# A change to a kernel

A Trainium2 kernel in Tile. Each change is traced through the code before it is run; then its result is given, and at the end why.

## The inputs

From the reference program:

~~~python
kernel_name = 'mk_perceiver_d2_seqx_r4_8e91da'
~~~

The reference program's inputs, by name, type and shape:

~~~text
x: float32 [32, 64, 256]
ctx_1024: float32 [32, 1601, 256]
mask_BxS2_ik0: int32 [32, 1601]
L0_xattn_wq: float32 [256, 256]
L0_xattn_bq: float32 [256]
L0_xattn_wk: float32 [256, 256]
L0_xattn_bk: float32 [256]
L0_xattn_wv: float32 [256, 256]
L0_xattn_bv: float32 [256]
L0_xattn_wo: float32 [256, 256]
L0_xattn_bo: float32 [256]
L0_attn_basis_q: float32 [32, 256]
L0_attn_phase_q: float32 [256, 32]
L0_attn_amp_q: float32 [256, 32]
L0_attn_basis_k: float32 [32, 256]
L0_attn_phase_k: float32 [256, 32]
L0_attn_amp_k: float32 [256, 32]
L0_attn_basis_v: float32 [32, 256]
L0_attn_phase_v: float32 [256, 32]
L0_attn_amp_v: float32 [256, 32]
L0_attn_basis_o: float32 [32, 256]
L0_attn_phase_o: float32 [256, 32]
L0_attn_amp_o: float32 [256, 32]
L0_ffn_Wg: float32 [256, 1]
L0_ffn_Wq: float32 [256, 256]
L0_ffn_Wk: float32 [256, 256]
L0_ffn_Wv: float32 [256, 256]
L0_ffn_Wo: float32 [256, 256]
L1_xattn_q_w: float32 [256, 256]
L1_xattn_q_b: float32 [256]
L1_xattn_k_w: float32 [256, 256]
L1_xattn_k_b: float32 [256]
L1_xattn_v_w: float32 [256, 256]
L1_xattn_v_b: float32 [256]
L1_attn_ln_gamma: float32 [256]
L1_attn_ln_beta: float32 [256]
L1_attn_w_qkv: float32 [256, 3072]
L1_attn_w_out: float32 [1024, 256]
L1_attn_log_temp: float32 [1]
L1_ffn_Wq: float32 [256, 512]
L1_ffn_bq: float32 [512]
L1_ffn_bn_gamma: float32 [64]
L1_ffn_bn_beta: float32 [64]
L1_ffn_sub_key0: float32 [32, 32]
L1_ffn_sub_key1: float32 [32, 32]
L1_ffn_expert_down: float32 [256, 256]
L1_ffn_expert_up: float32 [256, 256]
~~~

## The kernel

This version passes the check below. Parts that the changes do not touch are left out, as marked.

~~~python
# ... lines 1 to 4 stand in the diff
from concourse import bass_isa, mybir
from concourse._compat import with_exitstack
from concourse.masks import make_identity
F32 = mybir.dt.float32
F32R = mybir.dt.float32r
BF16 = mybir.dt.bfloat16
I32 = mybir.dt.int32
AF = mybir.ActivationFunctionType
# ... lines 13 to 15 left out
DRAM = bass.MemoryType.DRAM
P = 128
NB, NQ, D = 32, 64, 256
NT = NB * NQ // P
NTOK = NB * NQ
NG = NB // 4
NK = 1601
NCH = (NK + P - 1) // P
NKP = NCH * P
NKE = 1608
# ... lines 26 to 35 stand in the diff
NEG = -1.0e30
def drain(steps):
    while True:
        try:
# ... lines 40 to 42 left out
class Kernel:
    def __init__(self, ctx, tc, ins, out):
        self.tc, self.nc, self.ins, self.out = tc, tc.nc, ins, out
        self.flip = 0
        nc = self.nc
        self.const = ctx.enter_context(tc.tile_pool(name="const", bufs=1))
# ... lines 49 to 51 left out
        self.identb = self.const.tile([P, P], BF16, tag="identb", name="identb")
        nc.vector.tensor_copy(self.identb, self.ident)
        self.mhalf = self.const.tile([P, 16], F32, tag="mhalf", name="mhalf")
        nc.gpsimd.memset(self.mhalf, -0.5)
        self.sc = ctx.enter_context(tc.tile_pool(name="sa1_sc", bufs=1))
        keep = ctx.enter_context(tc.tile_pool(name="keep", bufs=1, space=DRAM))
# ... lines 58 to 61 left out
    def evac(self, dst, src):
        self.flip ^= 1
        if self.flip:
            self.nc.scalar.copy(dst, src)
# ... lines 66 to 71 left out
        with self.nc.allow_non_contiguous_dma(reason="a bias, once"):
# ... lines 73 to 82 left out
    def load_weight_T(self, pool, ps, name):
        raw = pool.tile([P, 2, D], F32, tag="wraw", name=f"raw_{name}", bufs=2)
# ... lines 85 to 87 left out
            tp = ps.tile([P, 512], F32, tag="mm", name=f"tp_{name}_{ic}")
# ... lines 89 to 94 left out
    def inv_sqrt(self, pool, var, eps, name):
        nc = self.nc
        shape = list(var.shape)
# ... lines 98 to 116 left out
    def layernorm_T(self, pool, ps, dst, name):
        nc = self.nc
        mv, rstd = self.norm_stats(pool, self.X, name)
        for g in range(4):
            xn = pool.tile([P, 4, D], F32, tag="ln_xn", name=f"{name}_xn{g}", bufs=2)
            for i in range(4):
                t = 4 * g + i
                nc.vector.tensor_scalar(
                    xn[:, i, :], self.X[:, t, :], mv[:, t, 0:1], rstd[:, t : t + 1],
                    ALU.subtract, ALU.mult,
                )
            for cc in range(2):
                tp = ps.tile([P, 512], F32, tag="mm", name=f"{name}_tp{g}_{cc}")
# ... lines 130 to 134 left out
    def project(self, ps, w, xT, col, n, name):
        t = ps.tile([P, 512], F32, tag="mm", name=name)
        for cc in range(2):
            self.nc.tensor.matmul(
                t[:, :n], w[:, cc, col : col + P], xT[:, cc, :], start=(cc == 0), stop=(cc == 1)
            )
        return t
    def power(self, pool, v, name):
        nc = self.nc
        shape = list(v.shape)
        y = pool.tile(shape, F32, tag="rq_y", name=f"{name}_y")
        t = pool.tile(shape, F32, tag="rq_t", name=f"{name}_t")
        nc.gpsimd.tensor_tensor(y, v, self.mhalf[:, : shape[1]], ALU.pow)
        nc.gpsimd.tensor_tensor(t, y, y, ALU.mult)
        nc.gpsimd.tensor_tensor(t, t, v, ALU.mult)
        nc.gpsimd.tensor_scalar(t, t, -0.5, 1.5, ALU.mult, ALU.add)
        nc.gpsimd.tensor_tensor(y, y, t, ALU.mult)
        return y
    def rsqrt(self, pool, var, eps, name):
# ... lines 154 to 165 stand in the diff
        shape = list(ph.shape)
        c1 = 6.28125
        c2 = float.fromhex("0x1.fb5p-10")
        c3 = 2.0 * math.pi - c1 - c2
        n = pool.tile(shape, F32, tag=tags[0], name=f"{name}_n")
        r = pool.tile(shape, F32, tag=tags[1], name=f"{name}_r")
        nc.vector.tensor_scalar(n, ph, 1.0 / (2.0 * math.pi), MAGIC, ALU.mult, ALU.add)
        nc.vector.tensor_scalar(n, n, MAGIC, None, ALU.subtract)
# ... lines 174 to 179 left out
    WNAMES = (
# ... lines 181 to 183 left out
    def load_x(self, t, n):
        xin = self.ins["x"].rearrange("b q d -> (b q) d").rearrange("(t p) d -> p t d", p=P)
        self.nc.sync.dma_start(self.X[:, t : t + n, :], xin[:, t : t + n, :])
    def biases(self, wp, n, which):
        b = self.WNAMES[n][3]
        got = []
        for x in which:
# ... lines 191 to 196 stand in the diff
    def stream_setup(self, wp, bg, bank):
# ... lines 198 to 211 stand in the diff
            self.load_natural(ph[:, :, sl], ins[f"L0_attn_phase_{x}"])
            self.load_natural(am[:, :, sl], ins[f"L0_attn_amp_{x}"])
            nc.sync.dma_start(bas[sl], ins[f"L0_attn_basis_{x}"])
            yield
        self.wff = [self.load_weight(wp, f"L0_ffn_W{x}") for x in "qkvo"]
        self.wg = self.load_cols(wp, ins["L0_ffn_Wg"].rearrange("n o -> (n o)"), 2, "wg")
        self.own = wp.tile([P, 4], F32, tag="own", name="own")
# ... lines 219 to 223 left out
        self.blk = wp.tile([P, P], F32, tag="blk", name="blk")
        nc.gpsimd.memset(self.blk, 0.0)
        for h in (slice(0, 64), slice(64, P)):
            nc.gpsimd.memset(self.blk[h, h], 1.0)
        self.blkb = wp.tile([P, P], BF16, tag="blkb", name="blkb")
        nc.vector.tensor_copy(self.blkb, self.blk)
        yield
        self.eye = wp.tile([P, NQ], BF16, tag="eye", name="eye")
        nc.vector.tensor_tensor(self.eye, self.ident[:, :64], self.ident[:, 64:], ALU.add)
        tri = bg.tile([P, P], F32, tag="oT", name="tri")
# ... lines 234 to 238 left out
        self.tri = wp.tile([P, NQ], BF16, tag="tri", name="tri64")
        for h in (slice(0, 64), slice(64, P)):
# ... lines 241 to 250 left out
        tp = bank("set_wt")
# ... lines 252 to 255 left out
        tp = bank("set_wo")
# ... lines 257 to 263 left out
        tp = bank("set_bt")
# ... lines 265 to 313 left out
            t = bg.tile([P, D], F32, tag="sp", name=f"sa1_{x}_t")
# ... lines 315 to 331 left out
    def weight_max(self, bg, which, got):
        nc = self.nc
        for i, (src, _) in enumerate(self.weight_pieces(which)):
            shape = [P] + list(src.shape)[1:]
            w = bg.tile(shape, F32, tag="sp", name=f"{which}_a{i}")
# ... lines 337 to 344 left out
    def weight_grid(self, which, got, bank):
        part = self.part_max(self.sc, got, f"{which}_am")
# ... lines 347 to 352 left out
    def weight_round(self, bg, which):
        nc = self.nc
        for i, (src, dst) in enumerate(self.weight_pieces(which)):
            shape = [P] + list(src.shape)[1:]
            w = bg.tile(shape, F32, tag="sp", name=f"{which}_b{i}")
# ... lines 358 to 369 left out
    def twice_normed(self, small, bg, t):
        nc = self.nc
        h = bg.tile([P, D], F32, tag="sp", name=f"sa1_h{t}")
        for i, src in enumerate((self.X[:, t, :], h)):
# ... lines 374 to 376 left out
            nc.vector.bn_stats(st[:, 0, :], src)
# ... lines 378 to 381 left out
            nc.vector.tensor_scalar(h, src, mv[:, 0, 0:1], rstd, ALU.subtract, ALU.mult)
# ... lines 383 to 394 left out
    def stream(self):
        nc, tc, ins = self.nc, self.tc, self.ins
        with ExitStack() as ctx:
            def pool(tag, bufs=1, **kw):
                return ctx.enter_context(tc.tile_pool(name=f"st_{tag}", bufs=bufs, **kw))
            wp = pool("wp")
            dram = pool("dram", space=DRAM)
            inp = pool("in", 2)
            kq = pool("kq")
            kp_ = pool("kst")
            vp_ = pool("v")
            pt = pool("pt", 3)
# ... lines 407 to 413 stand in the diff
            ps_a = pool("psa", 1, space=PSUM)
            ctx.enter_context(tc.manual_schedule())
            self.rows = dram.tile([NB, NKP], BF16, tag="rows", name="rows")
            self.wscale = {}
            acc = ps_a.tile([P, 8, NQ], F32, tag="acc", name="acc")
# ... lines 419 to 426 stand in the diff
                return ps_m.tile([P, 512], F32, tag="mm", name=name)
            def normed(g, name):
                x = self.X[:, 2 * g : 2 * g + 2, :]
                st = small.tile([P, 2, 6], F32, tag="st", name=f"{name}_st{g}")
# ... lines 431 to 438 left out
                for t in range(2):
                    nc.vector.tensor_scalar(
                        xn[:, t, :], x[:, t, :], mv[:, t, 0:1], rstd[:, t : t + 1],
                        ALU.subtract, ALU.mult,
                    )
                yield
                tp = bank(f"{name}_xt{g}")
# ... lines 446 to 451 left out
                xT = bg.tile([P, 2, 2 * P], F32, tag="xT", name=f"{name}_xT{g}")
                nc.scalar.copy(xT, tp.rearrange("p (c n) -> p c n", c=2))
                yield
                return xT
            def project(dst, w, xT, name):
                t = bank(name).rearrange("p (c n) -> p c n", c=2)
                for oc in range(2):
                    for cc in range(2):
                        nc.tensor.matmul(
                            t[:, oc, :], w[:, cc, oc * P : (oc + 1) * P], xT[:, cc, :],
# ... lines 462 to 465 left out
            def queries(n, g):
                name = f"xa{n}"
                if g == 0 and n == 1:
                    self.load_natural(self.wq, ins[self.WNAMES[n][0]])
                xT = yield from normed(g, name)
                qp = project(None, self.wq, xT, f"{name}_qp{g}")
# ... lines 472 to 480 left out
                nc.gpsimd.tensor_tensor(qf, qf, qs[:, 0], ALU.subtract)
                yield
                nc.vector.tensor_copy(qs[:, 1], qf)
                nc.gpsimd.tensor_tensor(qs[:, 2], qf, qs[:, 1], ALU.subtract)
# ... lines 485 to 487 left out
                qd = dq.tile([3, D, 2 * P], BF16, tag="qd", name=f"{name}_qd{g}")
                nc.sync.dma_start(qd.rearrange("s (c p) n -> p s c n", p=P), qs)
                waiting[0] = True
# ... lines 491 to 508 stand in the diff
                        tp[:, 4 * q4 : 4 * q4 + 4, :].rearrange("p h d -> p (h d)"),
                        raw[:, 2 * q4 : 2 * q4 + 2, :].rearrange("p b q -> p (b q)"), self.ident,
# ... lines 511 to 533 stand in the diff
            def finish(n, t):
                name = f"xa{n}_{t}"
                raw = bg.tile([P, 8, NQ], F32, tag="fraw", name=f"{name}_raw")
                nc.scalar.copy(raw, acc)
                yield
                yield
                o = yield from heads_out(raw, name, raw[:, :4])
                nc.vector.tensor_tensor(o, o, self.bv[n], ALU.add)
# ... lines 542 to 546 left out
                oT = yield from flipped(o, name, raw[:, 4:])
                ao = bank(f"{name}_ao")
                for c in range(2):
                    nc.tensor.matmul(
                        ao[:, :D], oT[:, c, :], self.wo[:, c, :], start=(c == 0), stop=(c == 1)
                    )
                nc.vector.tensor_tensor(o, ao[:, :D], self.bo, ALU.add)
                nc.vector.tensor_tensor(x, x, o, ALU.add)
                yield
            def attention(g, name, qT, kT, mask, out):
# ... lines 557 to 569 left out
                for t in range(2):
# ... lines 571 to 573 left out
                    for s in range(2):
                        sp = bank(f"{name}_s{g}_{t}_{s}").rearrange(
# ... lines 576 to 593 left out
                        sp = sp.rearrange("p c h k -> p (c h) k")
                        mx = small.tile([P, 8], F32, tag="mx8", name=f"{name}_mx{g}_{t}_{s}")
                        nc.vector.tensor_reduce(mx, sp, AX.X, ALU.max)
                        nc.vector.tensor_tensor(
                            e[:, s], sp, mx.unsqueeze(2).to_broadcast([P, 8, NQ]), ALU.subtract
# ... lines 599 to 603 left out
                    for s in range(2):
                        tp = bank(f"{name}_tp{g}_{t}_{s}").rearrange("p (a n) -> p a n", n=P)
# ... lines 606 to 611 left out
                        nc.scalar.copy(pT[:, 4 * s : 4 * s + 4, :], tp)
                        yield
                    av = bank(f"{name}_av{g}_{t}").rearrange("p (s q) -> p s q", q=NQ)
                    for b in range(2):
                        for q4 in range(4):
                            for hh in range(4):
                                j = hh % 2
                                r = slice(64 * j, 64 * j + 64)
                                pp = 4 * (q4 % 2 ^ b) + 2 * (q4 // 2) + hh // 2
                                nc.tensor.matmul(
                                    av[32 * hh : 32 * hh + 32, 2 * q4 + b, :],
                                    self.v2[r, 2 * t + b, (4 * q4 + hh) // 2, :],
                                    pT[r, pp, 64 * b : 64 * b + 64], start=True, stop=True,
                                )
# ... lines 626 to 633 stand in the diff
                nc_ = len(w)
                for b in range(4):
                    for j in range(2):
                        for cc in range(nc_):
                            nc.tensor.matmul(
                                vp[64 * j : 64 * j + 64, b, :],
                                xT[cc][:, b * NQ : (b + 1) * NQ],
# ... lines 641 to 643 left out
                nc.scalar.copy(
                    self.v2[:, :, :, :16], vp.rearrange("p b (a d) -> p b a d", d=16)
                )
            def self0(g):
                xT = yield from normed(g, "sa0")
                rp = bank(f"sa0_rp{g}")
                for cc in range(2):
                    nc.tensor.matmul(
                        rp[: 3 * NH, : 2 * P], self.basT[:, cc, : 3 * NH], xT[:, cc, :],
                        start=(cc == 0), stop=(cc == 1),
                    )
                rT = bg.tile([3 * NH, 2 * P], F32, tag="oT", name=f"sa0_rT{g}")
                nc.scalar.copy(rT, rp[: 3 * NH, : 2 * P])
                yield
                qp = bank(f"sa0_qp{g}").rearrange("p (c n) -> p c n", c=2)
                for c in range(2):
                    nc.tensor.matmul(
                        qp[:, c, :], self.wT[:NH, c * P : (c + 1) * P], rT[:NH],
# ... lines 662 to 677 left out
                def out(t, oT):
                    rp = bank(f"sa0_ro{g}_{t}")
# ... lines 680 to 693 left out
            def ffn0(g):
                xT = yield from normed(g, "ff0")
# ... lines 696 to 702 left out
                def two(tag):
# ... lines 704 to 788 left out
            def load(i, raw=None):
                if raw is None:
                    raw = inp.tile([P, 2, KG], F32, tag="raw", name=f"raw{i}", bufs=3)
# ... lines 792 to 799 left out
            def split(i):
                raw, n = raws.pop(i), 2 * width(i)
                hi = inp.tile([P, 2, KG], F32R, tag="chi", name=f"chi{i}", bufs=3)
                lo = inp.tile([P, 2, KG], F32R, tag="clo", name=f"clo{i}", bufs=3)
# ... lines 804 to 808 left out
            kds, vs, ksts, cuts, loads, due = {}, {}, {}, [], [], []
# ... lines 810 to 819 left out
            def tick(b=-1):
                if b < 0:
                    due[:], rest = loads[:], due[:]
                    del loads[:]
                    for one in rest:
                        one()
                left = 2
                for one in list(cuts):
                    work = one[1] == "work"
                    if one[0] > b and work:
                        if left == 0:
                            continue
                        left -= 1
                    while True:
                        one[1] = next(one[2], None)
                        if one[1] is None:
                            cuts.remove(one)
                        if one[1] is None or one[0] > b:
# ... lines 838 to 840 left out
            def parted(i, x, quick):
# ... lines 842 to 846 left out
                nc.scalar.copy(ks[:, 0, :, :m], x)
                eng.tensor_tensor(x, x, ks[:, 0, :, :m], ALU.subtract)
                eng.tensor_tensor(ks[:, 2, :, :m], x, upper(x), ALU.subtract)
                if not quick:
                    yield "wait"
                    yield "work"
                nc.scalar.copy(ks[:, 1, :, :m], upper(x))
# ... lines 854 to 860 stand in the diff
                p, tag, k = (inp, "raw", 3) if n else (bg, ("kz", "kT")[x - 1], 1)
                raw = p.tile([P, 2, D], F32, tag=tag, name=f"wraw{n}_{x}", bufs=k)
# ... lines 863 to 869 stand in the diff
                parts = {0: split(0)}
                wk, wv = cut(wraw.pop(), 0, 1), None
                turn = len(seq) // 2
                def keys(i):
                    m = 2 * width(i)
# ... lines 875 to 882 stand in the diff
                    for oc in range(2):
                        j = 0
                        for w, x in ((0, hi), (1, hi), (0, lo)):
                            for cc in range(2):
# ... lines 887 to 891 left out
                    for oc in range(2):
                        nc.vector.tensor_scalar(
                            r[:, oc, :m], kp[:, oc, :m], self.bk[n][:, oc : oc + 1], None,
# ... lines 895 to 897 left out
                    cuts.append([seq[i][0][0], next(steps), steps, i])
                    return 12 * m
                def values(i):
                    hi, lo = parts.pop(i)
# ... lines 902 to 905 left out
                    for j, (b, c) in enumerate(seq[i]):
                        vs[b, c] = v[:, j]
                    vp = bank(f"vp{i}").rearrange("p (i d) -> p i d", i=2)
                    for i1 in range(2):
                        o = slice(i1 * w_, (i1 + 1) * w_)
                        j = 0
                        for cc in range(2):
                            for x, w in ((hi, 0), (hi, 1), (lo, 0)):
# ... lines 914 to 918 left out
                    nc.scalar.copy(
# ... lines 920 to 922 left out
                def fetched(i):
                    if i < len(seq) and i not in raws and i not in parts:
                        raws[i] = None
                        loads.append(lambda: loaded(i))
                def loaded(i):
                    through(NEVER, i - 1 if i == turn + 2 else i - 3)
                    raws[i] = load(i)
                def through(b, i):
                    for one in [x for x in cuts if x[0] == b and x[3] <= i]:
                        for _ in one[2]:
                            pass
                        cuts.remove(one)
                def second(x):
# ... lines 936 to 941 stand in the diff
                parts[1] = split(1)
                two = []
                for i in range(len(seq)):
                    through(NEVER, i)
                    for b in range(2 * NB):
                        through(b, i - 3)
                    yield keys(i)
                    if i + 2 < len(seq):
                        cuts.append([NEVER, "work", halved(i + 2), i + 2])
                    if i == 0:
                        wv = cut(wraw.pop(), 0, 2)
                    if i == turn - 2:
                        loads.append(lambda: second(1))
                    elif i == turn - 1:
                        wk = cut(two[0], 1, 1)
                        loads.append(lambda: second(2))
                        fetched(i + 3)
                    elif i == turn:
                        wv = cut(two[1], 1, 2)
                        fetched(i + 3)
                        fetched(i + 4)
                    elif i < 2 or i > 5:
# ... lines 964 to 966 left out
            def fetch(u):
                b, q4 = divmod(u, 4)
                while keyed.get(b, 0) < NCH:
                    made[0] += next(proj)
# ... lines 971 to 993 stand in the diff
                ksts[u] = k
            def tokens(u):
                b, q4 = divmod(u, 4)
                return qsts[b // 4], 4 * q4, slice((b % 4) * NQ, (b % 4 + 1) * NQ)
            def maxima(u):
                q, h0, tok = tokens(u)
                k = ksts[u]
                mx = small.tile([P, 2, 4], F32, tag="mx", name=f"mx{u}")
                for g, (k0, n) in enumerate(NATGROUPS):
                    sp = [bank(f"sp{u}_{a}_{g}") for a in range(2)]
                    for a in range(2):
                        r = slice(64 * a, 64 * a + 64)
# ... lines 1006 to 1012 stand in the diff
                            mx[:, a, g : g + 1], sp[a][:, :n], AX.X, ALU.max
                        )
                    if g < 3:
                        yield
                neg = small.tile([P, 2], F32, tag="neg", name=f"neg{u}")
                nc.vector.tensor_reduce(neg, mx, AX.X, ALU.max, negate=True)
                mm = small.tile([P, 2, 2], BF16, tag="mm", name=f"mm{u}")
# ... lines 1020 to 1035 stand in the diff
                k = ksts[u]
                two = min(2, NCH - 2 * i)
                m = min(P, NK - 2 * i * P)
                sp = ps_t.tile([P, 2, 4, NQ], F32, tag="tp", name=f"tp{u}_{i}")
                for c in range(two):
# ... lines 1041 to 1047 stand in the diff
                nc.scalar.activation(e[:m, :two], sp[:m, :two], AF.Exp)
                return e
            def weighted(u, i, e):
                b, q4 = divmod(u, 4)
                slot = 2 * q4 + b % 2
                for c in range(2 * i, min(2 * i + 2, NCH)):
                    m = min(P, NK - c * P)
                    for h in range(4):
                        nc.tensor.matmul(
                            acc[32 * h : 32 * h + 17, slot, :], vs[b, c][:m, 4 * q4 + h, :],
                            e[:m, c - 2 * i, h, :], start=(c == 0), stop=(c == NCH - 1),
                        )
            NU = 2 * NB * 4
            proj = projections()
            made = [0]
            def keys_values(target, slack=0.0):
                while made[0] < target * PER_BATCH and (
                    banks[0] < 2 or made[0] < (target - slack) * PER_BATCH
                ):
                    got = next(proj, None)
                    if got is None:
                        return
                    made[0] += got
            ends, spare, groups, current = [], [], [], []
            def prepare():
                for which, n in (("L1_attn_w_qkv", 24), ("L1_attn_w_out", 8)):
                    got = self.sc.tile([P, n], F32, tag=f"wm{n}", name=f"{which}_m")
                    yield from self.weight_max(bg, which, got)
                    yield from self.weight_grid(which, got, bank)
                    yield from self.weight_round(bg, which)
                yield from self.temperature()
            def end_step():
                for queue in (ends, spare):
                    while queue:
                        n, t, steps = queue[0]
                        if next(steps, True) is None:
                            return
                        queue.pop(0)
                        if n == 1:
                            spare.append((2, t, self.twice_normed(small, bg, t)))
                        elif n == 0 and t % 2 == 1:
                            g = t // 2
                            groups.append((128 + 16 * g - 2, self0(g)))
                            groups.append((128 + 16 * g - 1, ffn0(g)))
            def group_step():
                while current or groups:
                    if not current:
                        groups.sort(key=lambda x: x[0])
                        current.append(groups.pop(0)[1])
                    if next(current[0], True) is None:
                        return
                    current.pop()
            raws = {0: load(0)}
            wraw = [weight(0, 1)]
            self.bk = self.biases(wp, 0, "k")
            raws[1] = load(1)
            wraw.insert(0, weight(0, 2))
            self.load_x(0, 2)
# ... lines 1106 to 1132 stand in the diff
                    made[0] += next(proj)
                    tick()
            banks_made(1)
            for _ in range(2):
# ... lines 1137 to 1141 left out
            assert waiting[0]
# ... lines 1143 to 1149 left out
            for i, _ in enumerate(maxima(0)):
                if i < 4:
                    banks_made(1)
            groups.append((15, self.stream_setup(wp, bg, bank)))
            late = []
            for u in range(NU):
# ... lines 1156 to 1161 stand in the diff
                    groups.append((u + 15, queries(*divmod((u + 15) // 16, NG))))
                if u + 2 < NU and u + 2 not in ksts:
                    fetch(u + 2)
                nat = maxima(u + 1) if u + 1 < NU else iter(())
                for i, js in enumerate(((0, 1, 2), (3, 4), (5, 6))):
                    for _ in range((2, 2, 0)[i]):
                        next(nat, None)
                    for done in late:
                        weighted(*done)
                        if done[1] == 6 and done[0] % 8 == 7:
                            n, t = divmod(done[0] // 8, NT)
                            ends.append((n, t, finish(n, t)))
                            next(ends[-1][2])
# ... lines 1175 to 1195 left out
    def part_max(self, pool, cols, name):
        part = pool.tile([P, 1], F32, tag="am_part", name=f"{name}_part")
        self.nc.vector.tensor_reduce(part, cols, AX.X, ALU.max)
        return part
    def spread_max(self, pool, part, name, bank):
        got = pool.tile([P, 1], F32, tag=name, name=name)
        tp = bank(f"{name}_all")[:, :P]
        self.nc.tensor.matmul(tp, part.to_broadcast([P, P]), self.ident, start=True, stop=True)
# ... lines 1204 to 1234 left out
    def exact_exp(self, pool, x, name):
# ... lines 1236 to 1240 left out
        hi = 0.693359375
# ... lines 1242 to 1255 left out
    def l1_self(self, one, qk):
        nc, tc, sc = self.nc, self.tc, self.sc
        temp = self.temp
        with ExitStack() as ctx:
            keep = ctx.enter_context(tc.tile_pool(name="sa1_keep", bufs=1))
            small = ctx.enter_context(tc.tile_pool(name="sa1_small", bufs=2))
# ... lines 1262 to 1274 left out
            def two(name, tags=(0, 1, 2, 3)):
# ... lines 1276 to 1416 left out
            rows = rz.rearrange("p t j a -> p t (j a)")
# ... lines 1418 to 1592 left out
    NE, NKEY, PAD = 256, 32, 36
    SENT, HIT = -1.0e30, 1.0e30
    PRODUCTS = {1: 4, 7: 5, 10: 6, 11: 7}
    def pk_setup(self, one, psum):
        nc, ins, NKEY = self.nc, self.ins, self.NKEY
        def tile(name, shape):
            return one.tile(shape, F32, tag=name, name=f"pk_{name}")
# ... lines 1600 to 1607 left out
        raw = tile("raw", [P, 2, D])
# ... lines 1609 to 1642 left out
        tp = psum("pk_kt")
# ... lines 1644 to 1646 left out
        tp = psum("pk_dt")
# ... lines 1648 to 1662 left out
    def pk_front(self, ctx, qk, add, two):
        nc, tc = self.nc, self.tc
        small = ctx.enter_context(tc.tile_pool(name="pk_fs", bufs=2))
        work = ctx.enter_context(tc.tile_pool(name="pk_fw", bufs=2))
# ... lines 1667 to 1680 left out
        def normed(t, n, got=None):
# ... lines 1682 to 1693 left out
            for i in range(n):
                nc.scalar.activation(
                    xn[:, i, :], self.X[:, t + i, :], AF.Identity,
                    bias=off[:, i : i + 1], scale=rstd[:, i : i + 1],
                )
            return xn
        def flipped(t, n, xn):
            tp = banks(f"pk_xt{t}")
            for cc in range(2):
                for i in range(n):
                    nc.tensor.transpose(
                        tp[:, cc, i * P : (i + 1) * P], xn[:, i, cc * P : (cc + 1) * P],
                        self.ident,
                    )
            nc.scalar.copy(hT[:, :, t * P : (t + n) * P], tp[:, :, : n * P])
# ... lines 1709 to 1738 left out
        for g in range(4):
# ... lines 1740 to 1749 left out
            if g == 0:
                add(12, 4)
                got = stats(12, 4)
# ... lines 1753 to 1756 left out
        def one(name):
            return small.tile([P, 1], F32, tag=name, name=f"pk_{name}")
# ... lines 1759 to 1783 left out
    def l1_ffn(self, hT, qT, G):
        nc, tc = self.nc, self.tc
        NE, NKEY, PAD, SENT, HIT = self.NE, self.NKEY, self.PAD, self.SENT, self.HIT
        with ExitStack() as ctx:
            big = ctx.enter_context(tc.tile_pool(name="pk_big", bufs=1))
            small = ctx.enter_context(tc.tile_pool(name="pk_small", bufs=2))
            work = ctx.enter_context(tc.tile_pool(name="pk_w", bufs=2))
# ... lines 1791 to 1796 left out
            def bank(name, tag):
                return psum.tile([P, 512], F32, tag=tag, name=name, bufs=1 + (tag in "bce"))
# ... lines 1799 to 1830 left out
            def scores(t):
                sp = bank(f"pk_sp{t}", "b")
# ... lines 1833 to 1837 left out
                raw = work.tile([P, 16, NKEY], F32, tag="sraw", name=f"pk_sraw{t}")
# ... lines 1839 to 1932 left out
            raws, nps, ws, prs, wps, aTs, ops = {}, {}, {}, {}, {}, {}, {}
# ... lines 1934 to 1996 left out
    def run(self):
        self.stream()
        with self.tc.tile_pool(name="pk_one", bufs=1) as one, self.tc.manual_schedule():
# ... lines 2000 to 2004 left out
def kernel(**inputs):
# ... lines 2006 to 2009 left out
    arrays, ins = {}, {}
    for name, value in inputs.items():
# ... lines 2012 to 2014 left out
        elif name in ("L1_xattn_q_w", "L1_xattn_k_w", "L1_xattn_v_w"):
# ... lines 2016 to 2018 left out
        ins[name] = nc.dram_tensor(
# ... lines 2020 to 2026 left out
~~~

## The check

Each version is built for the chip and then run in the instruction-level simulator with its race detector on. The run must end, and the outputs must be finite and agree with the reference within bounds. A version can fail by a data race, a semaphore race, a deadlock, NaN or inf, wrong values, a read of memory that it has not written, or a refusal by the build. The simulator fills memory that was never written with NaN and refuses most reads of bytes that still belong to an earlier tile. Tile gives a tile its slot at its first write; tiles of one tag take their slots in the order in which the code first writes them, while other ready work may be reordered; a deadlock over slots is found when the kernel is built.

## Change 1, to the kernel above

~~~diff
--- before.py
+++ after.py
@@ -1,4 +1,5 @@
 import math
+from itertools import product
 from contextlib import ExitStack
 import concourse.bass as bass
 import concourse.tile as tile
@@ -26,10 +27,8 @@
 KG = 2 * P
 MLAST = NKE - (NCH - 1) * P
 NATGROUPS = [(0, 401), (401, 400), (801, 400), (1201, 400)]
-ROWS = [slice(r + a, r + b, c) for r in (0, 64) for a, b, c in ((0, 32, 2), (1, 32, 2), (35, 51, 1))]
-MAXR, MASKR = slice(96, 98), slice(34, 99, 64)
-PARTS = ((0, 0), (0, 2), (1, 1), (0, 0), (2, 0), (1, 1))
-QPARTS = ((0, 2), (1, 0), (0, 1), (2, 0), (0, 1), (1, 0))
+FIRST, SECOND, THIRD = slice(0, 32, 2), slice(1, 32, 2), slice(33, 64, 2)
+MAXR, MASKR, ZERO = 32, 36, 40
 NH = 32
 INNER = 1024
 MAGIC = 12582912.0
@@ -154,12 +153,25 @@
         v = pool.tile(list(var.shape), F32, tag="rq_v", name=f"{name}_v")
         self.nc.gpsimd.tensor_scalar(v, var, eps, None, ALU.add)
         return self.power(pool, v, name)
-    def split_fp32r(self, pool, src, name, tag):
+    def split_fp32r(self, pool, src, name, tag, keys):
         nc = self.nc
-        hi = pool.tile(list(src.shape), F32R, tag=f"{tag}_hi", name=f"{name}_hi")
-        lo = pool.tile(list(src.shape), F32R, tag=f"{tag}_lo", name=f"{name}_lo")
-        nc.vector.tensor_copy(hi, src)
-        nc.vector.tensor_tensor(lo, src, hi.bitcast(F32), ALU.subtract)
+        hi = pool.tile([P, 2, D], F32R, tag=f"{tag}_hi", name=f"{name}_hi")
+        lo = pool.tile([P, 2, D], F32R, tag=f"{tag}_lo", name=f"{name}_lo")
+        views = [(src, hi, lo)]
+        if keys:
+            views = [
+                (
+                    src.rearrange("p c (q j a d) -> p a (c q) d j", j=2, a=2, d=16)[:, a],
+                    *(
+                        x.rearrange("p c (q d a j) -> p a (c q) d j", a=2, j=2, d=16)[:, a]
+                        for x in (hi, lo)
+                    ),
+                )
+                for a in range(2)
+            ]
+        for src, h, l in views:
+            nc.vector.tensor_copy(h, src)
+            nc.vector.tensor_tensor(l, src, h.bitcast(F32), ALU.subtract)
         return hi, lo
     def cosine(self, pool, dst, ph, name, tags):
         nc = self.nc
@@ -191,6 +203,17 @@
             full = self.ins[b % x if n else b + x]
             if x == "v":
                 got.append(self.load_row(wp, full, D, f"b{x}{n}"))
+            elif x == "k":
+                t = wp.tile([P, 2], F32, tag=f"bk{n}", name=f"bk{n}")
+                with self.nc.allow_non_contiguous_dma(reason="a bias, once"):
+                    for q, a, j in product(range(2), repeat=3):
+                        (self.nc.sync if n else self.nc.scalar).dma_start(
+                            t[64 * q + 2 * a + j : 64 * q + 64 : 4],
+                            full.rearrange("(c q j a d) -> q j a d c", q=2, j=2, a=2, d=16)[
+                                q, j, a
+                            ],
+                        )
+                got.append(t)
             else:
                 got.append(self.load_cols(wp, full, 2, f"b{x}{n}"))
         return got
@@ -198,14 +221,14 @@
         nc, ins = self.nc, self.ins
         self.wo = self.load_weight(wp, "L0_xattn_wo")
         self.bo = self.load_row(wp, ins["L0_xattn_bo"], D, "bo0")
-        for n, x in ((0, "v"), (1, "q"), (1, "k"), (1, "v")):
+        for n, x in ((0, "v"), (1, "q"), (1, "k")):
             dict(q=self.bq, k=self.bk, v=self.bv)[x].extend(self.biases(wp, n, x))
         yield
         self.wT = wp.tile([P, D], F32, tag="wT", name="wT")
         self.woT = wp.tile([NH, D], F32, tag="woT", name="woT")
         self.basT = wp.tile([P, 2, P], F32, tag="basT", name="basT")
         ph = bg.tile([P, 2, 4 * NH], F32, tag="kz", name="ph")
-        am = bg.tile([P, 2, 4 * NH], F32, tag="o", name="am")
+        am = bg.tile([P, 2, 4 * NH], F32, tag="xT", name="am")
         bas = bg.tile([P, D], F32, tag="kT", name="bas")
         for i, x in enumerate("qkvo"):
             sl = slice(i * NH, (i + 1) * NH)
@@ -407,7 +430,7 @@
             small = pool("s", 4)
             work = pool("w", 2)
             bg = pool("bg", 1)
-            dkv = pool("dk", 4, space=DRAM)
+            dkv = pool("dk", space=DRAM)
             dq = pool("dq", 2, space=DRAM)
             ps_t = pool("pst", 2, space=PSUM)
             ps_m = pool("psm", 5, space=PSUM)
@@ -419,8 +442,10 @@
             nc.vector.memset(acc, 0.0)
             def layer(b):
                 return b // NB
-            def parity(x):
-                return x.rearrange("p (j a) n -> a p j n", a=2)
+            def parity(x, a):
+                return x.rearrange("p (j a) n -> a p j n", a=2)[a]
+            def halves(x):
+                return x.rearrange("(r p) h n -> r p h n", r=2)
             banks = [0]
             def bank(name):
                 banks[0] += 1
@@ -491,18 +516,22 @@
                 yield
                 yield
                 q = qring[g % 2]
-                for x, (r, two) in enumerate(zip(ROWS, QPARTS)):
-                    for a, part in enumerate(two):
+                qh = halves(q)
+                for a in range(2):
+                    for r, rows, part in (
+                        (a, FIRST, 0), (1 - a, FIRST, 2), (a, SECOND, 1), (1 - a, SECOND, 0),
+                        (a, THIRD, 0), (1 - a, THIRD, 1),
+                    ):
                         nc.sync.dma_start(
-                            parity(q[r])[a],
+                            parity(qh[r, rows], a),
                             qd[part].rearrange("(j a d) n -> a d j n", a=2, d=16)[a],
                         )
-                    if x % 2:
-                        yield
-                nc.sync.dma_start(q[MAXR], q[51:53])
+                        if r != a:
+                            yield
+                nc.sync.dma_start(q[MAXR : P : 64], q[ZERO : P : 64])
                 qsts[NG * n + g] = q
                 yield
-            def heads_out(raw, name, o=None):
+            def heads_out(raw, name, o):
                 tp = bank(f"{name}_ot").rearrange("p (h d) -> p h d", d=32)
                 for q4 in range(4):
                     nc.tensor.transpose(
@@ -511,23 +540,17 @@
                     )
                 rs = small.tile([P, 16], F32, tag="rs", name=f"{name}_rc")
                 nc.vector.reciprocal(rs, tp[:, :, 16])
-                if o is None:
-                    o = bg.tile([P, 16, 16], F32, tag="o", name=f"{name}_o")
-                else:
-                    o = o.rearrange("p a (h d) -> p (a h) d", d=16)
+                o = o.rearrange("p a (h d) -> p (a h) d", d=16)
                 nc.vector.tensor_tensor(
                     o, tp[:, :, :16], rs.unsqueeze(2).to_broadcast([P, 16, 16]), ALU.mult
                 )
                 yield
                 return o.rearrange("p h d -> p (h d)")
-            def flipped(o, name, oT=None):
+            def flipped(o, name, oT):
                 tp = bank(f"{name}_oT").rearrange("p (c n) -> p c n", n=P)
                 for c in range(2):
                     nc.tensor.transpose(tp[:, c, :], o[:, c * P : (c + 1) * P], self.ident)
-                if oT is None:
-                    oT = bg.tile([P, 2, P], F32, tag="oT", name=f"{name}_oTs")
-                else:
-                    oT = oT.rearrange("p (c a) n -> p c (a n)", c=2)
+                oT = oT.rearrange("p (c a) n -> p c (a n)", c=2)
                 nc.scalar.copy(oT, tp[:, :2, :])
                 yield
                 return oT
@@ -626,8 +649,8 @@
                     raw = bg.tile([P, 8, NQ], F32, tag="kz", name=f"{name}_raw{g}_{t}")
                     nc.scalar.copy(raw, av)
                     yield
-                    o = yield from heads_out(raw, f"{name}_{g}_{t}")
-                    oT = yield from flipped(o, f"{name}_{g}_{t}")
+                    o = yield from heads_out(raw, f"{name}_{g}_{t}", raw[:, :4])
+                    oT = yield from flipped(o, f"{name}_{g}_{t}", raw[:, 4:])
                     yield from out(t, oT)
             def values(g, name, xT, w, cols):
                 vp = bank(f"{name}_v{g}").rearrange("p (b n) -> p b n", n=P)
@@ -854,7 +877,9 @@
                 yield "store"
                 for b, k0, n, o in spans(i):
                     nc.sync.dma_start(
-                        kds[b][:, :, k0 : k0 + n].rearrange("s (c p) n -> p s c n", p=P),
+                        kds[b].rearrange("s (c q) (h n) -> (q h) s c n", c=2, h=4)[
+                            :, :, :, k0 : k0 + n
+                        ],
                         ks[:, :, :, o : o + n],
                     )
             def weight(n, x):
@@ -863,7 +888,7 @@
                 self.load_natural(raw, ins[self.WNAMES[n][x]])
                 return raw
             def cut(raw, n, x):
-                return self.split_fp32r(wp, raw, f"w{n}_{x}", f"w{x}")
+                return self.split_fp32r(wp, raw, f"w{n}_{x}", f"w{x}", x == 1)
             keyed = {}
             NEVER = 2 * NB
             def projections():
@@ -875,8 +900,7 @@
                     hi, lo = parts[i]
                     n = layer(seq[i][0][0])
                     for b, _ in seq[i]:
-                        if b not in kds:
-                            kds[b] = dkv.tile([3, D, NKP], BF16, tag="kd", name=f"kd{b}")
+                        kds[b] = kdring[b % 4]
                         keyed[b] = keyed.get(b, 0) + 1
                     r = work.tile([P, 2, KG], F32, tag="kr", name=f"kr{i}", bufs=3)
                     kp = bank(f"kp{i}").rearrange("p (c n) -> p c n", c=2)
@@ -936,6 +960,11 @@
                     through(NEVER, turn - 2 + x)
                     two.append(weight(1, x))
                 def halved(i):
+                    if raws[i] is None:
+                        left = due + loads
+                        del due[:], loads[:]
+                        for one in left:
+                            one()
                     parts[i] = split(i)
                     return
                     yield
@@ -971,23 +1000,24 @@
                 tick(b)
                 k = kring[u % 3]
                 if u == 2:
-                    for r in (slice(32, 35), slice(51, 64), slice(96, 99), slice(115, P)):
-                        nc.sync.dma_start(k[r], kring[0][r])
-                for r, two in zip(ROWS, PARTS):
-                    rows = [
-                        kds[b][part, 64 * q4 : 64 * q4 + 64, :NKE] for part in two
-                    ]
-                    if two[0] == two[1]:
-                        nc.sync.dma_start(k[r], rows[0].rearrange("(h d) n -> d h n", d=16))
-                        continue
-                    for a, x in enumerate(rows):
+                    for r in (32, 96):
+                        nc.sync.dma_start(k[r : r + 32 : 2], kring[0][r : r + 32 : 2])
+                kh = halves(k).rearrange("r p (a j) n -> r a p (j n)", a=2)
+                d = kds[b][:, 16 * q4 : 16 * q4 + 16]
+                for rows, part in ((FIRST, 0), (THIRD, 1)):
+                    for r in range(2):
                         nc.sync.dma_start(
-                            parity(k[r])[a],
-                            x.rearrange("(j a d) n -> a d j n", a=2, d=16)[a],
+                            halves(k)[r, rows].rearrange("p h n -> p (h n)"), d[part]
+                        )
+                for a in range(2):
+                    for r in range(2):
+                        nc.sync.dma_start(
+                            kh[r, a, SECOND],
+                            d[0 if r == a else 2, :, 2 * a * NKP : 2 * a * NKP + 2 * NKP],
                         )
                 if layer(b) == 1:
                     nc.sync.dma_start(
-                        k[MASKR],
+                        k[MASKR : P : 64, :, :NKE],
                         self.rows[b % NB, :NKE].unsqueeze(0).unsqueeze(0)
                         .to_broadcast([2, 4, NKE]),
                     )
@@ -1006,7 +1036,7 @@
                         for j in range(2):
                             nc.tensor.matmul(
                                 sp[a][64 * j : 64 * j + 64, :n], q[r, h0 + 2 * j + a, tok],
-                                k[r, 2 * j + a, k0 : k0 + n], start=True, stop=True,
+                                k[r, 2 * a + j, k0 : k0 + n], start=True, stop=True,
                             )
                     for a in range(2):
                         nc.vector.tensor_reduce(
@@ -1020,16 +1050,19 @@
                 nc.vector.tensor_copy(mm[:, :, 0], neg)
                 nc.vector.tensor_tensor(mm[:, :, 1], neg, mm[:, :, 0], ALU.subtract)
                 yield
-                rp = ps_t.tile([P, 512], F32, tag="tp", name=f"rp{u}")
+                rp = bank(f"rp{u}")
                 for a in range(2):
-                    nc.tensor.matmul(
-                        rp[MAXR, a * P : (a + 1) * P], mm[:, a, :], self.identb,
-                        start=True, stop=True,
-                    )
-                nc.scalar.copy(
-                    parity(q[MAXR, h0 : h0 + 4, tok]).rearrange("a p j n -> p a j n"),
-                    rp[MAXR, : 2 * P].rearrange("p (a j n) -> p a j n", a=2, n=NQ),
-                )
+                    for x in range(2):
+                        r = MAXR + 64 * x
+                        nc.tensor.matmul(
+                            rp[r : r + 1, a * P : (a + 1) * P], mm[:, a, x : x + 1],
+                            self.identb, start=True, stop=True,
+                        )
+                for r in (slice(MAXR, MAXR + 1), slice(MAXR + 64, MAXR + 65)):
+                    nc.scalar.copy(
+                        q[r, h0 : h0 + 4, tok].rearrange("p (j a) n -> p a j n", a=2),
+                        rp[r, : 2 * P].rearrange("p (a j n) -> p a j n", a=2, n=NQ),
+                    )
                 yield
             def probabilities(u, i):
                 q, h0, tok = tokens(u)
@@ -1041,7 +1074,7 @@
                     k0 = (2 * i + c) * P
                     for h in range(4):
                         nc.tensor.matmul(
-                            sp[:m, c, h, :], k[:, h, k0 : k0 + m], q[:, h0 + h, tok],
+                            sp[:m, c, h, :], k[:, 2 * (h % 2) + h // 2, k0 : k0 + m], q[:, h0 + h, tok],
                             start=True, stop=True,
                         )
                 e = pt.tile([P, 2, 4, NQ], F32, tag="e", name=f"e{u}_{i}")
@@ -1106,27 +1139,36 @@
             self.wq = wp.tile([P, 2, D], F32, tag="wq", name="wq")
             self.load_natural(self.wq, ins[self.WNAMES[0][0]])
             self.bq, self.bv = self.biases(wp, 0, "q"), []
-            kring = [kp_.tile([P, 4, NKE], BF16, tag=f"kst{r}", name=f"kst{r}") for r in range(3)]
+            kring = [kp_.tile([P, 4, NKP], BF16, tag=f"kst{r}", name=f"kst{r}") for r in range(3)]
             qring = [kq.tile([P, 16, 2 * P], BF16, tag=f"qst{r}", name=f"qst{r}") for r in range(2)]
             for k in kring[:2]:
                 nc.gpsimd.memset(k, 0.0)
-                nc.gpsimd.memset(k[MAXR], 1.0)
+                for r in (MAXR, MAXR + 64):
+                    nc.gpsimd.memset(k[r : r + 1], 1.0)
             for q in qring:
                 nc.gpsimd.memset(q, 0.0)
                 for a in range(2):
+                    r = 64 * a + 32
                     nc.gpsimd.memset(
-                        q[32 + 64 * a : 35 + 64 * a].rearrange("p (j a) n -> p j a n", a=2)[:, :, a],
-                        1.0,
-                    )
+                        q[r : r + 5].rearrange("p (j a) n -> p j a n", a=2)[:, :, a], 1.0
+                    )
+            kdring = [
+                dkv.tile([3, 4 * 16, 4 * NKP], BF16, tag=f"kd{r}", name=f"kd{r}") for r in range(4)
+            ]
             early = kring[2].rearrange("p h n -> p (h n)").bitcast(F32)
             for i in range(6):
                 raws[2 + i] = load(
                     2 + i,
                     early[:, i * 2 * KG : (i + 1) * 2 * KG].rearrange("p (c n) -> p c n", c=2),
                 )
-            pad = bg.tile([NB, NKP - NK], BF16, tag="e", name="pad")
+            pad = bg.tile([P, 6, NKP - NK], BF16, tag="e", name="pad")
             nc.vector.memset(pad, 0.0)
-            nc.sync.dma_start(self.rows[:, NK:], pad)
+            nc.sync.dma_start(self.rows[:, NK:], pad[:NB, 0])
+            for kd in kdring:
+                nc.sync.dma_start(
+                    kd.rearrange("s (c q) (h n) -> (q h) (s c) n", c=2, h=4)[:, :, NKE:],
+                    pad[:, :, : NKP - NKE],
+                )
             steps = queries(0, 0)
             def banks_made(n):
                 for _ in range(n):
@@ -1156,6 +1198,13 @@
                 b, q4 = divmod(u, 4)
                 if u in (2, 3, 4):
                     self.load_x(1 << (u - 1), 1 << (u - 1))
+                if u == 133:
+                    assert not ends
+                    nc.sync.dma_start(
+                        self.bo,
+                        ins[self.WNAMES[1][3] % "v"].unsqueeze(0).to_broadcast([P, D]),
+                    )
+                    self.bv.append(self.bo)
                 if u in (8, 132):
                     spare.append((2, 0, prepare() if u == 8 else self.affine_grids(bg)))
                 if u % 16 == 1 and u + 15 < NU:
~~~

### Trace

1. Hunks in order.
 - Constants: row maps become FIRST/SECOND/THIRD inside each 64-row half; MAXR 32, MASKR 36, ZERO 40.
 - `split_fp32r`: key weight columns are permuted.
 - `biases`: `bk` is permuted to match.
 - `stream_setup`: layer 1's v bias is no longer loaded; `am` moves to tag `xT`.
 - `dkv` drops to one buffer per tag; `parity` changes and `halves` is new.
 - `queries`: q row DMAs are reordered, with more yields.
 - `heads_out`, `flipped`: destinations become required; attention reuses `raw`.
 - Key store and `kds` use a ring of four DRAM tiles; `halved` flushes loads.
 - `fetch`: wide DMAs; `maxima`: new k head index, and `rp` moves to `bank`.
 - Setup: memsets, `kring` width NKP, pad DMAs; at u == 133, `self.bo` is overwritten.

2. Do the weight columns and the store agree? The copy sends source column 64q+32j+16a+d (head 4q+2j+a) to column 64q+4d+2a+j. Chunk oc holds q = 2oc and 2oc+1, so partition p = 64(q%2)+4d+2a+j. The store view is `"s (c q) (h n) -> (q h) s c n"` with c=2, h=4, so p = 4q'+h', giving q' = 16(q%2)+d and h' = 2a+j. DRAM row c*32+q' is then 16*q4+d. `fetch` takes `16 * q4 : 16 * q4 + 16`, rows d = 0..15. For q4=3, d=5: column 64*3+20+h', oc=1, p=84+h', q'=21, row 53 = 48+5. They agree.

3. Are those views legal? (q h) merges because q's stride 4*NKP is four times h's NKP. (s c) merges because 64 rows is twice 32. In the weight, (c q) merges because 4*64 = 256. Vector operands carry three free dimensions, (8,16,2), within the three-dimensional patterns of a two-tensor Vector instruction. Both SBUF inputs start at partition 0. Legal.

4. Does `bk` match? Partitions `64*q + 2*a + j : 64*q+64 : 4` are 16 rows at 64q+4d+2a+j, and the source `[q, j, a]` is [16, 2] as (d, c). `product` yields q, a, j in the loop's order. For q=1, a=1, j=0 the start is 66, rows 66..126. The eight DMAs cover all 128 rows once. The odd starts belong to DMAs, not to a compute engine.

5. Do the product terms survive? Old r == a halves gave q0k0, q1k0, q0k1; the other half gave q2k0, q0k2, q1k1. New q writes: half a FIRST 0, SECOND 1, THIRD 0; half 1-a FIRST 2, SECOND 0, THIRD 1. New k: FIRST part 0, THIRD part 1, SECOND `0 if r == a else 2`. The same six terms pair.

6. Shapes in `fetch`: `halves(k)[r, rows]` flattened is [16, 4*NKP] = [16, 6656], and `d[part]` is [16, 6656]. For SECOND, `kh[r, a, SECOND]` is [16, 3328] and the slice `2*a*NKP` to `2*a*NKP + 2*NKP` is 3328 wide. Position 2a+j on both sides. `maxima` reads `k[r, 2 * a + j, ...]` against q head h0+2j+a. `probabilities` reads `2 * (h % 2) + h // 2`: h=1 gives 2 (a=1, j=0), h=2 gives 1 (a=0, j=1). Consistent.

7. Does every k row have a writer? FIRST covers even 0..30, SECOND odd 1..31, THIRD odd 33..63, and the same plus 64. Even 32..62 remain: memset for `kring[:2]`, and at u == 2 a copy of `r : r + 32 : 2` from `kring[0]` for r = 32 and 96. Columns NKE..NKP come from the pad DMA, [128, 6, 56] from `pad[:, :, :56]`; `pad` is wide enough at 63. Columns below NKE were already read whole by the old fetch. `early` needs 6*512 = 3072 floats of 3328. No unwritten byte reaches a read.

8. Max and mask rows: `q[r : r + 5]` sets rows 32..36 of half a to one for parity a. Rows 33 and 35 are overwritten by THIRD, and row 34 meets zero in k. Row 36 meets the mask once per head, as the other half's row 36 is zero. Rows 32 and 96 are reset from 40 and 104, which no DMA writes and the ones do not reach, so the maxima pass sees zero there. Then `rp[32]` takes the high part and `rp[96]` the low part, and k rows 32 and 96 are one for all heads. The full contraction subtracts the max once.

9. `rp` in PSUM: M=1 outputs start at partitions 32 and 96, legal column tiles. Four `start=True` matmuls share a bank, columns 0..127 and 128..255. The Trainium skill's PSUM page says a first matmul clears bits, not data, and nothing accumulates here, so the a=0 row survives a=1. ScalarE copies one partition at 32 and one at 96, same lane in and out. `(a j n)` matches columns a*128+64j+n. The bank is consumed before the yield, so one more slot of five is not held across one.

10. Can `kdring[b % 4]` overwrite keys still needed? A ring has no slot release, so a store for b+4 traced before a fetch of b would corrupt values. `keys_values` caps production at `target * PER_BATCH`; the extra `bank` counts can only hold it back through slack. Target values are left out. Once traced, dependencies on the DRAM tiles order reads before later stores.

11. Reused storage in attention: `raw[:, :4]` is overwritten after the transposes read `raw` and the multiply reads `tp`; `raw[:, 4:]` receives oT after that. [P,4,64] regroups to [P,16,16] and [P,2,128]. `out` bodies are partly left out; any `kz` allocation there is unseen. `finish` uses the same scheme on its own tile. `am` in `xT` sits inside one group, and groups run one at a time.

12. `self.bo` at u == 133: unit 127's last weighted work falls in u = 128, starting `finish(0, 15)`. It has five more yields after its first, so six further calls empty it, more than units 128..132 give at one call per unit. The calling lines are left out, and `assert not ends` guards the order. `bv[1]` is first wanted near u = 136. Layer 1's `finish` reaching `self.bo` after that depends on lines 542 to 546, left out.

13. `halved` flush: it runs pending loads, and `loaded(i')` calls `through(NEVER, i'-3)`, or i'-1 for turn+2. Re-entering the running generator needs a pending i' at least i+3 together with `raws[i] is None`. After the first two iterations, ordinary fetches run no further than i+2 in the iteration that queues `halved(i)`. Around `turn` the missing lines decide. More query yields (six instead of three) likewise lean on unseen pacing.

14. Space: `kring` grows 3*448 = 1344 bytes; layer 1's v row (1024) goes, and the printed users of tag `o` (1024) go. No growth.

15. Weighing: the permutation, the row map and the bias agree end to end. Remaining risk is pacing: the assertion, the query deadline and the generator flush, all met at build. The riskiest new access is the wide k fetch, closed by the store's `"s (c q) (h n) -> (q h) s c n"`. The forecast is a pass.

Verdict before the run: it passes the check (chance of passing: 77 in 100).

### Result

The version passed the check. It also gave the right result on a Trainium2 chip.

## Why change 1 passed

A near version produced NaN or inf:

~~~text
NonfiniteError: kst2_186 has 4 nan elements, 0.015586034912718203%
~~~

From that version to this one:

~~~diff
--- before.py
+++ after.py
@@ -1002,5 +1002,5 @@
                 if u == 2:
                     for r in (32, 96):
-                        nc.sync.dma_start(k[r : r + 32 : 4], kring[0][r : r + 32 : 4])
+                        nc.sync.dma_start(k[r : r + 32 : 2], kring[0][r : r + 32 : 2])
                 kh = halves(k).rearrange("r p (a j) n -> r a p (j n)", a=2)
                 d = kds[b][:, 16 * q4 : 16 * q4 + 16]
~~~

The layout change could most easily have broken in the rows no fetch writes. FIRST, SECOND and THIRD leave the even rows 32 to 62 and 96 to 126. In `kring[:2]` they come from `nc.gpsimd.memset(k, 0.0)`, with 1.0 then set in rows 32 and 96; `kring[2]` gets no memset and first serves as `early`, the landing space for raw float32 input. In layer 0 only `k[r : r + 32 : 2]`, copied from `kring[0]` at `u == 2`, replaces those bytes, for all 16 rows of each half; the mask that layer 1 loads reaches rows 36 and 100 alone.

The near version's step of 4 copied 8 rows per half and left 34, 38, ..., 62 and their twins at +64 holding halves of float32 words, read as BF16. The message fits: 4 elements at 0.015586% is 25664 = 64 × 401, the shape of `maxima`'s first group of keys for one half. Those 401 columns lie inside what `early` filled at head positions 0 to 2, so the NaNs are likely low float halves with an all-ones exponent, not bytes never written.

A zero in q does not protect: zero times NaN is NaN, and row 34 meets a one in q. The rule comes from the code: `maxima` contracts all 64 rows of a half. The rest holds because the weight columns, `bk` and the DRAM view share one permutation.

The trace in hindsight. The forecast was right. Step 7 decided it: it listed the even rows 32 to 62, their twins, and the copy at `u == 2` as writer for `kring[2]`, the line the near version breaks. Step 15 named the wide k fetch as riskiest instead.

One sentence of step 13 is false: re-entering the running generator does not need a pending i' of at least i+3. For turn+2, `loaded` calls `through(NEVER, i - 1 ...)`, so that load pending while `halved(turn)` or `halved(turn + 1)` runs would be enough, and the flush also runs a pending `second(x)`, whose `through(NEVER, turn - 2 + x)` the step does not count. The pass shows only that no such order arose here.

Steps 10, 12 and 13 rested on left-out lines: the targets of `keys_values`, the calls of `end_step`, and the lines around `turn`; step 11 left part of the `out` bodies open, and step 14 formed no total. The result settles these for the tested program: it built, `assert not ends` held, the ring gave right values, and space sufficed. The reported chip run also gave the right result.

To carry over. When a change moves rows within a buffer that first held other data, list the rows that no load writes and check that the one fill, with its start, end and step, covers each; zeros in the other operand do not hide NaN there.
